# A change to a kernel

A Trainium2 kernel in raw Bass. Each change is traced through the code before it is run; then its result is given, and at the end why.

## The inputs

From the reference program:

~~~python
kernel_name = 'mk_gnn_preln_d1_gnn_r64_e48b2e'
_drawn_inputs = setup_inputs
def setup_inputs(seed: int=0):
    np.random.seed(seed)
    _w = jnp.asarray
    def _rec_inputs():
        import jax
        import jax.numpy as jnp
        _gk = jax.random.key(seed)
        x = -0.0005121 + 1.001 * jax.random.normal(jax.random.fold_in(_gk, 1), (100000, 64), jnp.float32)
        src = jax.random.randint(jax.random.fold_in(_gk, 2), (25000,), 0, 100000, jnp.int32)
        dst = jax.random.randint(jax.random.fold_in(_gk, 3), (25000,), 0, 100000, jnp.int32)
        _o = jnp.argsort(dst, stable=True)
        src = src[_o]
        dst = dst[_o]
        edge_attr_64 = -6.74381e-05 + 0.999835 * jax.random.normal(jax.random.fold_in(_gk, 11), (25000, 64), jnp.float32)
        return (x, src, dst, edge_attr_64)
    x, src, dst, edge_attr_64 = _rec_inputs()
    def _L0_gnn_setup():
        import jax, jax.numpy as jnp
        import numpy as np
        N_NODES = 50000
        N_EDGES = 1250000
        D_NODE = 64
        D_EDGE = 64
        M_OUT = 64
        U_OUT = 64
        key = jax.random.key(seed)
        k1, k2, k3, k4, k5, k6 = jax.random.split(key, 6)
        H = jax.random.normal(k1, (N_NODES, D_NODE), dtype=jnp.float32)
        Xe = jax.random.normal(k2, (N_EDGES, D_EDGE), dtype=jnp.float32)
        id_Xe = jax.random.randint(k3, (2, N_EDGES), 0, N_NODES, dtype=jnp.int64)
        M_W = jax.random.normal(k4, (M_OUT, D_NODE + D_EDGE), dtype=jnp.float32) * 0.05
        M_b = jnp.zeros((M_OUT,), dtype=jnp.float32)
        U_W = jax.random.normal(k5, (U_OUT, D_NODE + M_OUT), dtype=jnp.float32) * 0.05
        U_b = jnp.zeros((U_OUT,), dtype=jnp.float32)
        return {'H': H, 'Xe': Xe, 'id_Xe': id_Xe, 'M_W': M_W, 'M_b': M_b, 'U_W': U_W, 'U_b': U_b}
    _L0_gnn_all = _L0_gnn_setup()
    _L0_gnn_in = {k: v for k, v in _L0_gnn_all.items() if k in ('M_W', 'M_b', 'U_W', 'U_b')}
    del _L0_gnn_all
    return {'x': x, 'src': src, 'dst': dst, 'edge_attr_64': edge_attr_64, 'L0_gnn_M_W': _L0_gnn_in['M_W'], 'L0_gnn_M_b': _L0_gnn_in['M_b'], 'L0_gnn_U_W': _L0_gnn_in['U_W'], 'L0_gnn_U_b': _L0_gnn_in['U_b']}
def setup_inputs(seed=0):
    import zlib
    import numpy as np
    out = dict(_drawn_inputs(seed))
    spreads = {'L0_gnn_M_b': (0.0, 0.741), 'L0_gnn_U_b': (0.0, 0.1)}
    factors = {}
    for name, (base, spread) in spreads.items():
        noise = np.random.default_rng([zlib.crc32(name.encode()), seed]).standard_normal(out[name].shape)
        drawn = base * np.exp(spread * noise) if base else spread * noise
        out[name] = jnp.asarray(drawn.astype(out[name].dtype))
    for name, factor in factors.items():
        out[name] = (out[name] * factor).astype(out[name].dtype)
    return out
~~~

## The kernel

This version passes the check below. Parts that the changes do not touch are left out, as marked.

~~~python
import concourse.bass as bass
from concourse import mybir
from concourse.alu_op_type import AluOpType as ALU
from contextlib import ExitStack
F32 = mybir.dt.float32
I32 = mybir.dt.int32
ACT = mybir.ActivationFunctionType
AX = mybir.AxisListType
P = 128
D = 64
EPS = 1e-5
def gnn_kernel(nc, x, src, dst, edge_attr, M_W, M_b, U_W, U_b, out):
    N = x.shape[0]
    E = src.shape[0]
    G = 8
    GROUP = 2 * P
    CHUNK = G * GROUP
    CHUNKS = N // CHUNK
    HEAD = N - CHUNKS * CHUNK
    HEAD_G = HEAD // GROUP
    HEAD_P = (HEAD - HEAD_G * GROUP) // 2
    R = 2 * G
    HALF = R // 2 * D
    NX = 4
    PAIRS = CHUNKS // 2
    assert CHUNKS % NX == 0 and HEAD % 2 == 0
    J = 8
    BLOCK = P * J
    BLOCKS = -(-E // BLOCK)
    REST_P = (E - (BLOCKS - 1) * BLOCK) // J
    LAG = 3
    assert REST_P * J == E - (BLOCKS - 1) * BLOCK and BLOCKS % 2 == 1 and LAG % 2 == 1
    assert PAIRS - 1 + 2 == BLOCKS and (BLOCKS - LAG - 2) % 2 == 0
    HALF_AT, NODE_AT, YW = 2 * D, 2 * D + 1, 2 * D + 4
    WINDOW = 112
    TILES = -(-E // P)
    FAR = 1 << 20
    FINE = 200
    COARSE = E // FINE
    Q = (CHUNKS + 1) * G // 4
    assert COARSE * FINE == E and COARSE <= P and Q <= P
    ctx = ExitStack()
    with ctx:
        def sb(name, shape, dt=F32):
            return ctx.enter_context(nc.sbuf_tensor(name, shape, dt))
        given = []
        def sem(name, n=0):
            s = ctx.enter_context(nc.semaphore(name))
            if n:
                given.append((s, n))
            return s
        def over(s, n):
            return n + sum(g for t, g in given if t is s)
        messages = nc.dram_tensor("messages", [BLOCKS * BLOCK, YW], F32, kind="Internal").ap()
        table = nc.dram_tensor("table", [(CHUNKS + 1) * CHUNK, D], F32, kind="Internal").ap()
        first_dram = nc.dram_tensor("first_dram", [4 * Q], I32, kind="Internal").ap()
        column = sb("column", [P, P])
# ... lines 58 to 65 left out
        MH, ME, UH, UZ = range(4)
# ... lines 67 to 84 left out
        first_i = sb("first_i", [P, 4], I32)
        first_row = sb("first_row", [1, 4 * Q], I32)
        wide = sb("wide", [P, 4])
        unfit = sb("unfit", [P, 7])
# ... lines 89 to 101 left out
        res = [sb(f"res{k}", [P, R, D]) for k in range(2)]
# ... lines 103 to 112 left out
        hg = sb("hg", [P, J, D])
# ... lines 114 to 116 left out
        dev_g = sb("dev_g", [P, J])
        rdev_g = sb("rdev_g", [P, J])
        hgT = sb("hgT", [P, J * D])
        eaT = sb("eaT", [P, J * D])
# ... lines 121 to 133 left out
        bank = [ctx.enter_context(nc.psum_tensor(f"bank{k}", [P, 512], F32)) for k in range(8)]
# ... lines 135 to 150 left out
        next_loaded = sem("next_loaded")
        plan_const = sem("plan_const")
        plan_step = sem("plan_step")
        plan_cols = sem("plan_cols")
        plan_turned = sem("plan_turned")
        coarse_ready = sem("coarse_ready")
        fine_loaded = sem("fine_loaded")
        first_ready = sem("first_ready")
        first_stored = sem("first_stored")
        first_loaded = sem("first_loaded")
        unfit_ready = sem("unfit_ready")
        unfit_counted = sem("unfit_counted")
        general_ready = sem("general_ready")
        index_cleared = sem("index_cleared")
        index_loaded = [sem(f"index_loaded{k}") for k in range(2)]
        index_ready = sem("index_ready")
        numbers_ready = sem("numbers_ready")
        src_ready = sem("src_ready")
        ea_loaded = [sem(f"ea_loaded{k}") for k in range(2)]
        gathered = [sem(f"gathered{k}") for k in range(2)]
        g_total = sem("g_total")
        g_centred = sem("g_centred")
        g_squared = sem("g_squared")
        g_side = sem("g_side")
        g_number = sem("g_number")
        g_var = sem("g_var")
        g_dev = sem("g_dev")
        g_rdev = sem("g_rdev")
        g_h = sem("g_h")
        e_turned = sem("e_turned")
        h_turned = sem("h_turned", 1)
# ... lines 182 to 217 left out
        even_ready = sem("even_ready", 2)
# ... lines 219 to 221 left out
        stored = [sem(f"stored{k}", 16) for k in range(2)]
        def node_rows(t, begin):
            return t[bass.ds(begin, CHUNK), :].rearrange("(g p i) d -> p g (i d)", g=G, i=2)
        def by_group(tile):
            return tile[:].rearrange("p (g i) d -> p g (i d)", i=2)
        def spread(stat, n):
            return stat[:].unsqueeze(2).to_broadcast([P, n, D])
        def pair_of(tile, q):
            return tile[:, 2 * q:2 * q + 2, :].rearrange("p i d -> p (i d)")
        def edges(i, m):
            return 2 * i + m, m % 2, i + m // 2
        def chunk(i, m):
            return NX * i + m, m
        def turns(i, m):
            return i + m // NX
        def before(i, m):
            return 2 * i + m // 2
        def chunk_begin(i, m):
            return 0 if isinstance(i, int) and NX * i + m == CHUNKS else HEAD + (NX * i + m) * CHUNK
        def wait_alone(engine, s, value):
            engine.wait_ge(s, value)
            engine.sem_inc(went, 1)
        def both_ways(engine, fast, slow):
            engine.wait_ge(general_ready, 1)
            unfits = engine.value_load(general[0:1, 0:1], min_val=0, max_val=1)
            with engine.If(unfits == 0):
                fast()
            with engine.Else():
                slow()
        def blocks_alone(engine, step):
            with engine.Fori(0, (BLOCKS - LAG) // 2) as i:
                for k in range(2):
                    step(*edges(i, LAG + k))
        def pairs(engine, pair, windows):
            def block_of(i, m):
                there = windows and not (isinstance(i, int) and LAG + 2 * i + m // 2 >= BLOCKS)
                return edges(i, LAG + m // 2) if there else None
            pair(0, 0, block_of(0, 0), edges(0, LAG - 1) if windows else None, windows)
            loops = (BLOCKS - LAG - 1) // 2
            with engine.Fori(0, loops) as i:
                for m in (2, 4):
                    pair(i, m, block_of(i, m), block_of(i, m - 2), windows)
            for j in range(2 * loops + 1, PAIRS):
                pair(0, 2 * j, block_of(0, 2 * j), block_of(0, 2 * j - 2), windows)
            pair(0, CHUNKS, None, None, windows)
        block = ctx.enter_context(nc.Block())
        @block.sync
        def _(sp):
            for s, n in given:
                sp.sem_inc(s, n)
            def by_edge(dram, b, n, m=P):
                return dram[b * BLOCK:b * BLOCK + n * m * J].rearrange("(b p j) -> p b j", p=m, j=J)
            def load_edges(b, k, t, n=P):
                if t is not None:
                    wait_alone(sp, e_turned, b - 1)
                sp.dma_start(ea[k][:n, :, :], edge_attr[bass.ds(b * BLOCK, n * J), :].rearrange("(p j) d -> p j d", j=J)).then_inc(ea_loaded[k], 16)
            def load_numbers(dram, tile, k):
                b, n = ((0, LAG), (LAG, BLOCKS - 1 - LAG))[k]
                sp.dma_start(tile[:, b:b + n, :], by_edge(dram, b, n)).then_inc(index_loaded[k], 16)
                if k == 1:
                    sp.dma_start(tile[:REST_P, BLOCKS - 1:BLOCKS, :], by_edge(dram, BLOCKS - 1, 1, REST_P)).then_inc(index_loaded[1], 16)
            def load_x(n):
                sp.dma_start(by_group(xs[n]), node_rows(x, HEAD + n * CHUNK)).then_inc(x_loaded[n], 16)
            sp.wait_ge(index_cleared, 2)
            load_numbers(src, src_all, 0)
# ... lines 287 to 303 left out
            load_x(2)
            load_x(3)
            sp.dma_start(node_bias_row[:], U_b.rearrange("(a d) -> a d", a=1).to_broadcast([P, D])).then_inc(node_bias_loaded, 16)
            for k in range(NX):
                for h in (0, D):
                    sp.dma_start(win[k][WINDOW:WINDOW + 1, :, h:h + D],
                                 U_b.rearrange("(a b d) -> a b d", a=1, b=1).to_broadcast([1, G, D])).then_inc(bias_rows, 16)
            load_edges(3, 1, 1)
            sp.wait_ge(first_ready, 1)
            sp.dma_start(first_dram.rearrange("(q s) -> q s", s=4), first_i[:Q, :]).then_inc(first_stored, 16)
            sp.wait_ge(first_stored, 16)
            sp.dma_start(first_row[:], first_dram.rearrange("(a q) -> a q", a=1)).then_inc(first_loaded, 16)
            sp.wait_ge(first_loaded, 16)
            def load_windows(i, m):
                n, _ = chunk(i, m)
                _, starts = nc.values_load_multi_w_load_instructions(first_row[0:1, bass.ds(n * G, G)], engines=[sp.engine], min_val=0, max_val=E,
                                                                           skip_runtime_bounds_check_because="they count edges: 0 to E")
                if isinstance(i, int) and n == CHUNKS:
                    slots = (BLOCKS // 2 + 1, BLOCKS // 2)
                else:
                    slots = i + (m // 2 + 1) // 2 + 1, i + (m // 2 + 2) // 2
                for k in range(2):
                    wait_alone(sp, ys_stored[k], over(ys_stored[k], 16 * slots[k]))
                wait_alone(sp, pre_ready, over(pre_ready, 2 * (n - 3)))
                for g in range(G):
                    sp.dma_start(win[m % NX][:WINDOW, g, :], messages[bass.ds(starts[g], WINDOW), :]).then_inc(win_loaded[m % NX], 16)
            def fast():
                def edges_and_windows(i, m, next_block, last):
                    if next_block:
                        b, k, t = next_block
                        load_edges(b, k, t, REST_P if last else P)
                    load_windows(i, m)
                    load_windows(i, m + 1)
                sp.wait_ge(bias_rows, 16 * 2 * NX)
                loops = (BLOCKS - 1 - LAG - 2) // 2 - 1
                load_windows(0, 0)
                load_edges(*edges(0, LAG + 1))
                load_windows(0, 1)
                with sp.Fori(0, loops) as i:
                    for m in (2, 4):
                        edges_and_windows(i, m, edges(i, LAG + 1 + m // 2), False)
                for j in range(2 * loops + 1, PAIRS):
                    b = LAG + 1 + j
                    edges_and_windows(0, 2 * j, edges(0, b) if b < BLOCKS else None, b == BLOCKS - 1)
                load_windows(0, CHUNKS)
            def slow():
                load_edges(*edges(0, LAG + 1))
                with sp.Fori(0, (BLOCKS - LAG - 3) // 2) as i:
                    for k in range(2):
                        load_edges(*edges(i, LAG + 2 + k))
                for b in range(LAG + 2 + 2 * ((BLOCKS - LAG - 3) // 2), BLOCKS):
                    load_edges(*edges(0, b), REST_P if b == BLOCKS - 1 else P)
                sp.wait_ge(bias_ready, 1)
                for c in range(CHUNKS + 1):
                    sp.dma_start(table[c * CHUNK:(c + 1) * CHUNK, :].rearrange("(p r) d -> p (r d)", p=P), node_bias[:]).then_inc(table_filled, 16)
                sp.wait_ge(ys_stored[0], over(ys_stored[0], 16 * (BLOCKS // 2 + 1)))
                sp.wait_ge(ys_stored[1], over(ys_stored[1], 16 * (BLOCKS // 2)))
                sp.wait_ge(table_filled, 16 * (CHUNKS + 1))
                sp.dma_start(yt[:], messages[0:P, :]).then_inc(y_loaded, 16)
                with sp.Fori(1, TILES) as t:
                    wait_alone(sp, t_written, 16 * t)
                    sp.dma_start(yt[:], messages[bass.ds(t * P, P), :]).then_inc(y_loaded, 16)
                sp.wait_ge(t_written, 16 * TILES)
                sp.wait_ge(bias_rows, 16 * 2 * NX)
                def load_table(i, m):
                    n, _ = chunk(i, m)
                    wait_alone(sp, pre_ready, over(pre_ready, 2 * (n - 3)))
                    sp.dma_start(win[m % NX][:, :, 0:2 * D], node_rows(table, chunk_begin(i, m))).then_inc(win_loaded[m % NX], 16)
# ... lines 372 to 377 left out
        def _(pool):
# ... lines 379 to 382 left out
            nc.gpsimd.iota(row[:], pattern=[[0, 1]], base=0, channel_multiplier=1, allow_small_or_imprecise_dtypes=True).then_inc(const_ready, 1)
            nc.gpsimd.iota(begin_i[:], pattern=[[GROUP, 5]], base=HEAD, channel_multiplier=4 * GROUP).then_inc(plan_const, 1)
            nc.gpsimd.iota(allowed_i[:], pattern=[[0, 2]], base=0, channel_multiplier=1).then_inc(plan_const, 1)
            def gather(b, k, t, used=True):
                if used:
                    wait_alone(pool, gathered[k], 16 * J * t)
                nc.gpsimd.tensor_copy(src_i[k][:], src_all[:, b, :] if isinstance(b, int) else src_all[:, bass.ds(b, 1), :].rearrange("p b j -> p (b j)")).then_inc(src_ready, 1)
                if used:
                    wait_alone(pool, g_centred, b - 1)
                wait_alone(pool, src_ready, b + 1)
                for j in range(J):
                    pool.indirect_dma_start(out=xg[k][:, j, :], out_offset=None, in_=x[:, :],
                                            in_offset=bass.IndirectOffsetOnAxis(ap=src_i[k][:, j:j + 1], axis=0)).then_inc(gathered[k], 16)
            pool.wait_ge(index_loaded[0], 32)
            gather(*edges(0, 0), False)
# ... lines 398 to 400 left out
            for s in range(5):
                pool.indirect_dma_start(out=fine[:Q, s, :], out_offset=None, in_=dst.rearrange("(r c) -> r c", c=FINE),
                                        in_offset=bass.IndirectOffsetOnAxis(ap=coarse_i[:Q, s:s + 1], axis=0)).then_inc(fine_loaded, 16)
            gather(*edges(0, 2))
            pool.wait_ge(index_loaded[1], 64)
            gather(*edges(0, LAG))
            def scale(i, m):
                n, _ = chunk(i, m)
                pool.wait_ge(n_rdev, n + 1)
                nc.gpsimd.tensor_tensor(xc[m % 2][:], xc[m % 2][:], spread(rdev[m % 2], R), ALU.mult).then_inc(n_h, 1)
            def add_rows(i, m):
                pool.wait_ge(odd_relu, over(odd_relu, before(i, m) + 1))
                nc.gpsimd.tensor_tensor(res[1][:, G:R, :], res[1][:, G:R, :], xs[m % NX][:, G:R, :], ALU.add).then_inc(odd_added, 1)
            def pair(i, m, b, prev, windows):
                begins, ends = isinstance(i, int) and m == 0, isinstance(i, int) and m == CHUNKS
                if b and not (isinstance(i, int) and b[0] == BLOCKS - 1):
                    gather(*edges(i, LAG + 1 + m // 2))
                if begins:
                    return
                scale(i, m)
                add_rows(i, m - 1)
                if not ends:
                    scale(i, m + 1)
            def slow():
# ... lines 425 to 431 left out
                with pool.Fori(0, TILES) as t:
                    wait_alone(pool, y_read, t + 1)
                    pool.indirect_dma_start(out=t_old[:], out_offset=None, in_=table[:, :],
                                            in_offset=bass.IndirectOffsetOnAxis(ap=read_i[:], axis=0),
                                            bounds_check=N - 1, oob_is_err=False).then_inc(t_read, 16)
                    wait_alone(pool, t_summed, t + 1)
                    wait_alone(pool, y_write, t + 1)
                    pool.indirect_dma_start(out=table[:, :], out_offset=bass.IndirectOffsetOnAxis(ap=write_i[:], axis=0),
                                            in_=t_new[:], in_offset=None,
                                            bounds_check=N - 1, oob_is_err=False).then_inc(t_written, 16)
# ... lines 442 to 444 left out
        def _(dve):
# ... lines 446 to 457 left out
            def step(instruction):
                steps.append(instruction.then_inc(plan_step, 1))
                dve.wait_ge(plan_step, len(steps))
            def number_blocks(b, n):
                part = slice(b, b + n)
                step(nc.vector.tensor_single_scalar(half_i[:, part, :], dst_all[:, part, :], 1, ALU.logical_shift_right))
                step(nc.vector.tensor_single_scalar(odd_i[:, part, :], dst_all[:, part, :], 1, ALU.bitwise_and))
                step(nc.vector.tensor_copy(number_all[:, part, :, 0:1], half_i[:, part, :].unsqueeze(3)))
                step(nc.vector.tensor_copy(number_all[:, part, :, 1:2], dst_all[:, part, :].unsqueeze(3)))
                step(nc.vector.tensor_scalar(side_all[:, part, :, 0:1], odd_i[:, part, :].unsqueeze(3), -1.0, 1.0, ALU.mult, ALU.add))
                nc.vector.tensor_copy(side_all[:, part, :, 1:2], odd_i[:, part, :].unsqueeze(3)).then_inc(numbers_ready, 1)
            def edge_sum(b, k, t):
                dve.wait_ge(gathered[k], 16 * J * (t + 1))
                nc.vector.tensor_reduce(total_g[:], xg[k][:], AX.X, ALU.add).then_inc(g_total, 1)
            def edge_centre(b, k, t):
                dve.wait_ge(g_total, b + 1)
                dve.wait_ge(h_turned, over(h_turned, b))
                nc.vector.scalar_tensor_tensor(out=hg[:], in0=spread(total_g, J), scalar=-1.0 / D, in1=xg[k][:],
                                               op0=ALU.mult, op1=ALU.add).then_inc(g_centred, 1)
            def edge_variance(b, k, t):
                dve.wait_ge(g_squared, b + 1)
                nc.vector.tensor_reduce(var_g[:], sqg[:], AX.X, ALU.add).then_inc(g_var, 1)
            def edge_inverse(b, k, t):
                dve.wait_ge(g_dev, b + 1)
                nc.vector.reciprocal(rdev_g[:], dev_g[:]).then_inc(g_rdev, 1)
            def edge_scale(b, k, t):
                dve.wait_ge(g_rdev, b + 1)
                nc.vector.tensor_tensor(hg[:], hg[:], spread(rdev_g, J), ALU.mult).then_inc(g_h, 1)
            def edge_norm(b, k, t):
                for part in (edge_sum, edge_centre, edge_variance, edge_inverse, edge_scale):
                    part(b, k, t)
            def plan():
                dve.wait_ge(rows_loaded, 16)
                dve.wait_ge(plan_const, 2)
                nc.vector.tensor_copy(dcol[:COARSE, :], dst_rows[:COARSE, 0:1].to_broadcast([COARSE, P])).then_inc(plan_cols, 1)
                step(nc.vector.tensor_copy(begin[:], begin_i[:]))
                odd_q = Q - G // 4
                step(nc.vector.tensor_scalar(allowed[:], row[:], float(odd_q), -float(N), ALU.is_ge, ALU.mult))
                step(nc.vector.tensor_scalar(begin[:], begin[:], allowed[:], None, ALU.add))
                step(nc.vector.tensor_single_scalar(allowed_i[:], allowed_i[:], 2, ALU.logical_shift_right))
                step(nc.vector.tensor_copy(allowed[:], allowed_i[:, 0:1]))
                step(nc.vector.tensor_scalar(allowed[:], allowed[:], float(BLOCK), float(2 * BLOCK - WINDOW), ALU.mult, ALU.add))
                dve.wait_ge(plan_turned, 1)
                step(nc.vector.tensor_copy(row_starts[:, 0:COARSE], pb[:, 0:COARSE]))
                step(nc.vector.tensor_tensor(coarse_less[:], row_starts[:, 0:COARSE].unsqueeze(1).to_broadcast([P, 5, COARSE]),
                                             begin[:].unsqueeze(2).to_broadcast([P, 5, COARSE]), ALU.is_lt))
                step(nc.vector.tensor_reduce(coarse[:], coarse_less[:], AX.X, ALU.add))
                step(nc.vector.tensor_scalar(coarse[:], coarse[:], -1.0, 0.0, ALU.add, ALU.max))
                nc.vector.tensor_copy(coarse_i[:], coarse[:]).then_inc(coarse_ready, 1)
            def plan_end():
# ... lines 508 to 514 left out
                step(nc.vector.tensor_reduce(within[:Q], fine_less[:Q], AX.X, ALU.add))
                step(nc.vector.scalar_tensor_tensor(out=first[:Q], in0=coarse[:Q], scalar=float(FINE), in1=within[:Q], op0=ALU.mult, op1=ALU.add))
                nc.vector.tensor_copy(first_i[:Q], first[:Q, 0:4]).then_inc(first_ready, 1)
                step(nc.vector.tensor_scalar(unfit[:Q, 1:2], first[:Q, 3:4], allowed[:Q], None, ALU.is_gt))
                step(nc.vector.tensor_tensor(wide[:Q], first[:Q, 1:5], first[:Q, 0:4], ALU.subtract))
                step(nc.vector.tensor_scalar(unfit[:Q, 2:6], wide[:Q], float(WINDOW), None, ALU.is_gt))
                nc.vector.tensor_reduce(unfit_sum[:], unfit[:, 0:6], AX.X, ALU.max).then_inc(unfit_ready, 1)
            def sum_rows(i, m):
                n, _ = chunk(i, m)
                dve.wait_ge(x_loaded[m % NX], 16 * (turns(i, m) + 1))
                nc.vector.tensor_reduce(total[:], xs[m % NX][:], AX.X, ALU.add).then_inc(n_total, 1)
            def centre(i, m):
                n, _ = chunk(i, m)
                dve.wait_ge(n_total, n + 1)
                dve.wait_ge(n_turned, over(n_turned, 2 * n - 2))
                nc.vector.scalar_tensor_tensor(out=xc[m % 2][:], in0=spread(total, R), scalar=-1.0 / D, in1=xs[m % NX][:],
                                               op0=ALU.mult, op1=ALU.add).then_inc(n_centred, 1)
            def find_hits(i, m):
                n, _ = chunk(i, m)
                odd = isinstance(i, int) and n == CHUNKS
                dve.wait_ge(win_loaded[m % NX], 16 * G * (turns(i, m) + 1))
                dve.wait_ge(pre_ready, over(pre_ready, 2 * n - 2))
                dve.wait_ge(n_base, n + 1)
                nc.vector.scalar_tensor_tensor(out=hit[m % 2][:WINDOW], in0=slot[:WINDOW], scalar=0.0 if odd else base[:WINDOW, 0:1],
                                               in1=win[m % NX][:WINDOW, :, HALF_AT:HALF_AT + 1].to_broadcast([WINDOW, G, P]),
                                               op0=ALU.add, op1=ALU.is_equal).then_inc(hit_ready, 1)
            def move_base(i, m):
                n, _ = chunk(i, m)
                dve.wait_ge(hit_ready, n + 1)
                nc.vector.tensor_scalar(base[:], base[:], float(CHUNK // 2), None, ALU.add).then_inc(n_base, 1)
            def variance(i, m):
                n, _ = chunk(i, m)
                dve.wait_ge(n_squared, n + 1)
                nc.vector.tensor_reduce(var[:], sq[:], AX.X, ALU.add).then_inc(n_var, 1)
            def inverse(i, m):
                n, _ = chunk(i, m)
                dve.wait_ge(n_dev, n + 1)
                dve.wait_ge(n_h, over(n_h, n - 1))
                nc.vector.reciprocal(rdev[m % 2][:], dev[:]).then_inc(n_rdev, 1)
            def finish(i, m):
                n, k = chunk(i, m)[0], m % 2
                dve.wait_ge(stored[k], over(stored[k], 16 * before(i, m)))
                for h in range(2 - k):
                    dve.wait_ge(pre_ready, over(pre_ready, 2 * n + h + 1))
                    half = slice(h * G, (h + 1) * G)
                    nc.vector.scalar_tensor_tensor(out=res[k][:, half, :], in0=pre[k][h][:].rearrange("p (r d) -> p r d", d=D),
                                                   scalar=0.0, in1=xs[m % NX][:, half, :], op0=ALU.max, op1=ALU.add).then_inc(odd_ready if k else even_ready, 1)
            def invert_scale(n):
                inverse(0, n)
                dve.wait_ge(n_rdev, n + 1)
                nc.vector.tensor_tensor(xc[n][:], xc[n][:], spread(rdev[n], R), ALU.mult).then_inc(n_h, 1)
            plan()
            dve.wait_ge(index_loaded[0], 32)
# ... lines 568 to 570 left out
            edge_norm(*edges(0, 0))
            sum_rows(0, 0)
            centre(0, 0)
            variance(0, 0)
            invert_scale(0)
            edge_norm(*edges(0, 1))
            plan_end()
            sum_rows(0, 1)
            centre(0, 1)
            dve.wait_ge(unfit_counted, 1)
            nc.vector.tensor_scalar(general[:], pre[1][1][0:1, 0:1], 1.0, None, ALU.min).then_inc(general_ready, 1)
            edge_sum(*edges(0, 2))
            edge_centre(*edges(0, 2))
            variance(0, 1)
            edge_variance(*edges(0, 2))
            dve.wait_ge(index_loaded[1], 64)
            number_blocks(LAG, BLOCKS - LAG)
            edge_inverse(*edges(0, 2))
            edge_scale(*edges(0, 2))
            invert_scale(1)
            dve.wait_ge(const_ready, 3)
            def pair(i, m, b, prev, windows):
                begins, ends = isinstance(i, int) and m == 0, isinstance(i, int) and m == CHUNKS
                if not begins:
                    sum_rows(i, m)
                if b:
                    edge_sum(*b)
                if not begins:
                    centre(i, m)
                if b:
                    edge_centre(*b)
                if windows and not begins:
                    find_hits(i, m - 1)
                if not begins:
                    variance(i, m)
                if b:
                    edge_variance(*b)
                if windows and not begins:
                    move_base(i, m - 1)
                if not begins:
                    finish(i, m - 2)
                    inverse(i, m)
                if not begins and not ends:
                    sum_rows(i, m + 1)
                if b:
                    edge_inverse(*b)
                if not begins and not ends:
                    centre(i, m + 1)
                if b:
                    edge_scale(*b)
                if not begins:
                    finish(i, m - 1)
                if not begins and not ends:
                    variance(i, m + 1)
                if windows:
                    find_hits(i, m)
                if not begins and not ends:
                    inverse(i, m + 1)
                if windows and not ends:
                    move_base(i, m)
                if ends:
                    finish(i, m)
            def slow():
                dve.wait_ge(node_bias_loaded, 16)
                nc.vector.tensor_copy(node_bias[:].rearrange("p (r d) -> p r d", d=D),
                                      node_bias_row[:].unsqueeze(1).to_broadcast([P, R, D])).then_inc(bias_ready, 1)
                blocks_alone(dve, edge_norm)
                with dve.Fori(0, TILES) as t:
# ... lines 639 to 643 left out
                    dve.wait_ge(y_same, t + 1)
                    nc.vector.tensor_tensor(earlier[:], same[:], below[:], ALU.mult).then_inc(y_earlier, 1)
                    dve.wait_ge(y_earlier, t + 1)
                    nc.vector.tensor_reduce(n_before[:], earlier[:], AX.X, ALU.add).then_inc(y_before, 1)
                    dve.wait_ge(y_before, t + 1)
                    nc.vector.tensor_scalar(at_f[:], n_before[:], 0.0, float(FAR), ALU.is_gt, ALU.mult).then_inc(y_at, 1)
                    dve.wait_ge(y_at, t + 1)
                    nc.vector.tensor_tensor(write_i[:], at_f[:], yt[:, NODE_AT:NODE_AT + 1], ALU.add).then_inc(y_write, 1)
# ... lines 652 to 656 left out
                pairs(dve, pair, False)
            both_ways(dve, lambda: pairs(dve, pair, True), slow)
        @block.scalar
        def _(act):
            act.wait_ge(ident_ready, 9)
            act.wait_ge(bias_loaded, 32)
            def edge_square(b, k, t):
                act.wait_ge(g_centred, b + 1)
                nc.scalar.activation(sqg[:], hg[:], ACT.Square, scale=D ** -0.5).then_inc(g_squared, 1)
            def edge_features(b, k, t):
                act.wait_ge(e_turned, b + 1)
                nc.scalar.copy(eaT[:], pa[:, :]).then_inc(eaT_ready, 1)
            def edge_deviation(b, k, t):
                act.wait_ge(g_var, b + 1)
                nc.scalar.activation(dev_g[:], var_g[:], ACT.Sqrt, bias=eps_t[:]).then_inc(g_dev, 1)
            def edge_relu(b, k, t):
                act.wait_ge(h_turned, over(h_turned, b + 1))
                nc.scalar.activation(hgT[:], pa[:, :], ACT.Relu).then_inc(hgT_ready, 1)
            def edge_message(b, k, t):
                act.wait_ge(g_msg, b + 1)
                nc.scalar.activation(msgT[:], pa[:, :], ACT.Relu, bias=msg_bias[:]).then_inc(msgT_ready, 1)
            def edge_numbers(b, k, t):
                act.wait_ge(numbers_ready, 1 if isinstance(b, int) and b < LAG else 2)
                act.wait_ge(ys_stored[k], over(ys_stored[k], 16 * t))
                nc.scalar.copy(ys[k][:, :, HALF_AT:NODE_AT + 1], number_all[:, bass.ds(b, 1), :, :].rearrange("p b j c -> p (b j) c")).then_inc(g_number, 1)
                nc.scalar.copy(side[k][:], side_all[:, bass.ds(b, 1), :, :].rearrange("p b j c -> p (b j) c")).then_inc(g_side, 1)
            def edge_rows(b, k, t, s):
                if s == 0:
                    act.wait_ge(g_update, b + 1)
                    act.wait_ge(g_side, b + 1)
                for j in range(J):
                    done = nc.scalar.activation(ys[k][:, j, s * D:(s + 1) * D], pb[:, j * D:(j + 1) * D], ACT.Identity, scale=side[k][:, j, s:s + 1])
                done.then_inc(ys_ready, 1)
            def edge_store(b, k, t):
                act.wait_ge(ys_ready, over(ys_ready, 2 * b + 2))
                act.wait_ge(g_number, b + 1)
                act.dma_start(messages[bass.ds(b * BLOCK, BLOCK), :].rearrange("(p j) d -> p j d", j=J), ys[k][:]).then_inc(ys_stored[k], 16)
            def edge_copies(b, k, t):
                for part in (edge_features, edge_square, edge_deviation, edge_relu, edge_message):
                    part(b, k, t)
                edge_numbers(b, k, t)
                for s in range(2):
                    edge_rows(b, k, t, s)
                edge_store(b, k, t)
            def square(i, m):
                n, _ = chunk(i, m)
                act.wait_ge(n_centred, n + 1)
                act.wait_ge(n_var, over(n_var, n))
                nc.scalar.activation(sq[:], xc[m % 2][:], ACT.Square, scale=D ** -0.5).then_inc(n_squared, 1)
            def deviation(i, m):
                n, _ = chunk(i, m)
                act.wait_ge(n_var, over(n_var, n + 1))
                nc.scalar.activation(dev[:], var[:], ACT.Sqrt, bias=eps_t[:]).then_inc(n_dev, 1)
            def relu(i, m):
                n, _ = chunk(i, m)
                act.wait_ge(pre_ready, over(pre_ready, 2 * (n - 1)))
                for h in range(2):
                    act.wait_ge(n_turned, over(n_turned, 2 * n + h + 1))
                    nc.scalar.activation(hT[m % 2][:, h, :], turned[h][:], ACT.Relu).then_inc(hT_ready, 1)
            def last_relu(i, m):
                n, _ = chunk(i, m)
                act.wait_ge(stored[1], over(stored[1], 16 * before(i, m)))
                act.wait_ge(pre_ready, over(pre_ready, 2 * n + 2))
                nc.scalar.activation(res[1][:, G:R, :], pre[1][1][:].rearrange("p (r d) -> p r d", d=D), ACT.Relu).then_inc(odd_relu, 1)
            def store(i, m):
                n, _ = chunk(i, m)
                if m % 2:
                    act.wait_ge(odd_ready, over(odd_ready, before(i, m) + 1))
                    act.wait_ge(odd_added, before(i, m) + 1)
                else:
                    act.wait_ge(even_ready, over(even_ready, 2 * before(i, m) + 2))
                act.dma_start(node_rows(out, chunk_begin(i, m)), by_group(res[m % 2])).then_inc(stored[m % 2], 16)
                if not (isinstance(i, int) and n + NX > CHUNKS):
                    act.dma_start(by_group(xs[m % NX]), node_rows(x, chunk_begin(i, m + NX))).then_inc(x_loaded[m % NX], 16)
            b0, b1, b2 = (edges(0, b) for b in range(LAG))
            edge_features(*b0)
            edge_square(*b0)
            edge_deviation(*b0)
            edge_relu(*b0)
            square(0, 0)
            deviation(0, 0)
            edge_message(*b0)
            edge_square(*b1)
            edge_deviation(*b1)
            edge_features(*b1)
            edge_relu(*b1)
            edge_numbers(*b0)
            edge_rows(*b0, 0)
            edge_rows(*b0, 1)
            edge_store(*b0)
            edge_message(*b1)
            edge_numbers(*b1)
            relu(0, 0)
            square(0, 1)
            edge_rows(*b1, 0)
            edge_square(*b2)
            deviation(0, 1)
            edge_rows(*b1, 1)
            edge_deviation(*b2)
            edge_store(*b1)
            edge_features(*b2)
            edge_relu(*b2)
            def pair(i, m, b, prev, windows):
                begins, ends = isinstance(i, int) and m == 0, isinstance(i, int) and m == CHUNKS
                if begins and windows:
                    edge_square(*b)
                    edge_deviation(*b)
                    edge_message(*prev)
                    edge_features(*b)
                    edge_relu(*b)
                    edge_numbers(*prev)
                    edge_rows(*prev, 0)
                    edge_rows(*prev, 1)
                    edge_store(*prev)
                    edge_message(*b)
                    return
                if not begins:
                    square(i, m)
                if prev:
                    edge_numbers(*prev)
                if b:
                    edge_square(*b)
                if prev:
                    edge_rows(*prev, 0)
                if not begins:
                    deviation(i, m)
                if b:
                    edge_deviation(*b)
                if not begins:
                    relu(i, m - 1)
                if prev:
                    edge_rows(*prev, 1)
                if not begins:
                    store(i, m - 2)
                if not begins and not ends:
                    square(i, m + 1)
                if b:
                    edge_features(*b)
                if prev:
                    edge_store(*prev)
                if b:
                    edge_relu(*b)
                if not begins:
                    last_relu(i, m - 1)
                if not begins and not ends:
                    deviation(i, m + 1)
                if not begins:
                    relu(i, m)
                    store(i, m - 1)
                if b:
                    edge_message(*b)
            def store_odd():
                act.wait_ge(even_ready, over(even_ready, 2 * (CHUNKS // 2) + 2))
                act.dma_start(out[0:HEAD_G * GROUP, :].rearrange("(g p i) d -> p g (i d)", g=HEAD_G, i=2),
                              by_group(res[0])[:, 0:HEAD_G, :]).then_inc(stored[0], 16)
                act.dma_start(out[HEAD_G * GROUP:HEAD, :].rearrange("(p i) d -> p (i d)", i=2),
                              by_group(res[0])[:HEAD_P, HEAD_G, :]).then_inc(stored[0], 16)
                act.wait_ge(stored[0], over(stored[0], 16 * (CHUNKS // 2 + 2)))
                act.wait_ge(stored[1], over(stored[1], 16 * (CHUNKS // 2)))
            def fast():
                pairs(act, pair, True)
                store_odd()
            def slow():
                edge_message(*b2)
                edge_numbers(*b2)
                edge_rows(*b2, 0)
                edge_rows(*b2, 1)
                edge_store(*b2)
                blocks_alone(act, edge_copies)
                pairs(act, pair, False)
                store_odd()
            both_ways(act, fast, slow)
        @block.tensor
        def _(pe):
# ... lines 831 to 839 left out
            def edge_turn_features(b, k, t):
                pe.wait_ge(ea_loaded[k], 16 * (t + 1))
                pe.wait_ge(msgT_ready, over(msgT_ready, b))
                for q in range(J // 2):
                    done = nc.tensor.transpose(pa[:, q * P:(q + 1) * P], pair_of(ea[k], q), ident[:])
                done.then_inc(e_turned, 1)
            def edge_turn_rows(b, k, t):
                pe.wait_ge(g_h, b + 1)
                pe.wait_ge(eaT_ready, b + 1)
                for q in range(J // 2):
                    done = nc.tensor.transpose(pa[:, q * P:(q + 1) * P], pair_of(hg, q), ident[:])
                done.then_inc(h_turned, 1)
            def edge_message(b, k, t):
                pe.wait_ge(hgT_ready, b + 1)
                nc.tensor.matmul(pa[:, :], weight[:, MH, :], hgT[:], start=True, stop=False)
                nc.tensor.matmul(pa[:, :], weight[:, ME, :], eaT[:], start=False, stop=True).then_inc(g_msg, 1)
            def edge_update(b, k, t):
                pe.wait_ge(msgT_ready, over(msgT_ready, b + 1))
                pe.wait_ge(ys_ready, over(ys_ready, 2 * b))
                for q in range(J // 2):
                    done = nc.tensor.matmul(pb[:, q * P:(q + 1) * P], msgT[:, q * P:(q + 1) * P], weight[:, UZ, :], start=True, stop=True)
                done.then_inc(g_update, 1)
            def edge_products(b, k, t):
                for part in (edge_turn_features, edge_turn_rows, edge_message, edge_update):
                    part(b, k, t)
            def turn_rows(i, m):
                n, _ = chunk(i, m)
                pe.wait_ge(n_h, over(n_h, n + 1))
                for h in range(2):
                    pe.wait_ge(hT_ready, over(hT_ready, 2 * n - 1 + h))
                    for q in range(G // 2):
                        done = nc.tensor.transpose(turned[h][:, q * P:(q + 1) * P], pair_of(xc[m % 2], h * G // 2 + q), ident[:])
                    done.then_inc(n_turned, 1)
            def products(i, m, windows):
                n, _ = chunk(i, m)
                if windows:
# ... lines 876 to 878 left out
                for h in range(2):
# ... lines 880 to 883 left out
                    else:
                        pe.wait_ge(even_ready, over(even_ready, 2 * before(i, m) - 1 + h))
                    for q in range(G // 2):
                        g = h * G // 2 + q
# ... lines 888 to 891 left out
                        else:
                            done = nc.tensor.matmul(part, ident[:], win[m % NX][:, g, 0:2 * D], start=False, stop=True)
                    done.then_inc(pre_ready, 1)
            edge_products(*edges(0, 0))
            turn_rows(0, 0)
# ... lines 897 to 906 left out
            edge_update(*edges(0, 2))
            def pair(i, m, b, prev, windows):
                begins, ends = isinstance(i, int) and m == 0, isinstance(i, int) and m == CHUNKS
                if b:
                    edge_turn_features(*b)
                if not begins:
                    products(i, m - 1, windows)
                if b:
                    edge_turn_rows(*b)
                if not begins:
                    turn_rows(i, m)
                if b:
                    edge_message(*b)
                products(i, m, windows)
                if b:
                    edge_update(*b)
                if not begins and not ends:
                    turn_rows(i, m + 1)
            def slow():
                blocks_alone(pe, edge_products)
                with pe.Fori(0, TILES) as t:
                    pe.wait_ge(y_cols, t + 1)
                    nc.tensor.transpose(pa[:, 0:P], dcol[:], ident[:]).then_inc(y_rows, 1)
                    pe.wait_ge(y_same, t + 1)
                    nc.tensor.matmul(pb[:, 0:2 * D], same[:], yt[:, 0:2 * D], start=True, stop=True).then_inc(y_sum, 1)
                pairs(pe, pair, False)
            both_ways(pe, lambda: pairs(pe, pair, True), slow)
_INS = ["x", "src", "dst", "edge_attr_64", "L0_gnn_M_W", "L0_gnn_M_b", "L0_gnn_U_W", "L0_gnn_U_b"]
def kernel(**inputs):
# ... lines 936 to 940 left out
    for name in _INS:
        a = _np.ascontiguousarray(inputs[name])
        arrays[f"in_{name}"] = a
        args.append(nc.dram_tensor(f"in_{name}", a.shape, mybir.dt.from_np(a.dtype), kind="ExternalInput").ap())
    out = nc.dram_tensor("out_dram", inputs["x"].shape, F32, kind="ExternalOutput").ap()
# ... lines 946 to 949 left out
~~~

## The check

Each version is built for the chip and then run in the instruction-level simulator with its race detector on. The run must end, and the outputs must be finite and agree with the reference within bounds. A version can fail by a data race, a semaphore race, a deadlock, NaN or inf, wrong values, a read of memory that it has not written, or a refusal by the build. The simulator fills memory that was never written with NaN and refuses most reads of bytes that still belong to an earlier tile.

## Change 1, to the kernel above

~~~diff
--- before.py
+++ after.py
@@ -480,11 +480,8 @@
             def edge_inverse(b, k, t):
                 dve.wait_ge(g_dev, b + 1)
                 nc.vector.reciprocal(rdev_g[:], dev_g[:]).then_inc(g_rdev, 1)
-            def edge_scale(b, k, t):
-                dve.wait_ge(g_rdev, b + 1)
-                nc.vector.tensor_tensor(hg[:], hg[:], spread(rdev_g, J), ALU.mult).then_inc(g_h, 1)
             def edge_norm(b, k, t):
-                for part in (edge_sum, edge_centre, edge_variance, edge_inverse, edge_scale):
+                for part in (edge_sum, edge_centre, edge_variance, edge_inverse):
                     part(b, k, t)
             def plan():
                 dve.wait_ge(rows_loaded, 16)
@@ -586,7 +583,6 @@
             dve.wait_ge(index_loaded[1], 64)
             number_blocks(LAG, BLOCKS - LAG)
             edge_inverse(*edges(0, 2))
-            edge_scale(*edges(0, 2))
             invert_scale(1)
             dve.wait_ge(const_ready, 3)
             def pair(i, m, b, prev, windows):
@@ -610,14 +606,11 @@
                 if not begins:
                     finish(i, m - 2)
                     inverse(i, m)
+                if b:
+                    edge_inverse(*b)
                 if not begins and not ends:
                     sum_rows(i, m + 1)
-                if b:
-                    edge_inverse(*b)
-                if not begins and not ends:
                     centre(i, m + 1)
-                if b:
-                    edge_scale(*b)
                 if not begins:
                     finish(i, m - 1)
                 if not begins and not ends:
@@ -669,6 +662,11 @@
             def edge_deviation(b, k, t):
                 act.wait_ge(g_var, b + 1)
                 nc.scalar.activation(dev_g[:], var_g[:], ACT.Sqrt, bias=eps_t[:]).then_inc(g_dev, 1)
+            def edge_scale(b, k, t):
+                act.wait_ge(g_rdev, b + 1)
+                for j in range(J):
+                    done = nc.scalar.activation(hg[:, j, :], hg[:, j, :], ACT.Identity, scale=rdev_g[:, j:j + 1])
+                done.then_inc(g_h, 1)
             def edge_relu(b, k, t):
                 act.wait_ge(h_turned, over(h_turned, b + 1))
                 nc.scalar.activation(hgT[:], pa[:, :], ACT.Relu).then_inc(hgT_ready, 1)
@@ -692,7 +690,7 @@
                 act.wait_ge(g_number, b + 1)
                 act.dma_start(messages[bass.ds(b * BLOCK, BLOCK), :].rearrange("(p j) d -> p j d", j=J), ys[k][:]).then_inc(ys_stored[k], 16)
             def edge_copies(b, k, t):
-                for part in (edge_features, edge_square, edge_deviation, edge_relu, edge_message):
+                for part in (edge_features, edge_square, edge_deviation, edge_scale, edge_relu, edge_message):
                     part(b, k, t)
                 edge_numbers(b, k, t)
                 for s in range(2):
@@ -732,12 +730,14 @@
             edge_features(*b0)
             edge_square(*b0)
             edge_deviation(*b0)
+            edge_scale(*b0)
             edge_relu(*b0)
             square(0, 0)
             deviation(0, 0)
             edge_message(*b0)
             edge_square(*b1)
             edge_deviation(*b1)
+            edge_scale(*b1)
             edge_features(*b1)
             edge_relu(*b1)
             edge_numbers(*b0)
@@ -755,21 +755,10 @@
             edge_deviation(*b2)
             edge_store(*b1)
             edge_features(*b2)
+            edge_scale(*b2)
             edge_relu(*b2)
             def pair(i, m, b, prev, windows):
                 begins, ends = isinstance(i, int) and m == 0, isinstance(i, int) and m == CHUNKS
-                if begins and windows:
-                    edge_square(*b)
-                    edge_deviation(*b)
-                    edge_message(*prev)
-                    edge_features(*b)
-                    edge_relu(*b)
-                    edge_numbers(*prev)
-                    edge_rows(*prev, 0)
-                    edge_rows(*prev, 1)
-                    edge_store(*prev)
-                    edge_message(*b)
-                    return
                 if not begins:
                     square(i, m)
                 if prev:
@@ -784,6 +773,8 @@
                     edge_deviation(*b)
                 if not begins:
                     relu(i, m - 1)
+                if b:
+                    edge_scale(*b)
                 if prev:
                     edge_rows(*prev, 1)
                 if not begins:
~~~

### Trace

1. The diff in order.
 - `edge_scale` leaves the Vector queue. It was `tensor_tensor` on `hg` with `rdev_g`, waiting `g_rdev` and incrementing `g_h`. `edge_norm` loses its fifth part.
 - The Vector prelude loses `edge_scale(*edges(0, 2))`.
 - In the Vector `pair`, `edge_inverse(*b)` moves ahead of `sum_rows(i, m + 1)`, and `edge_scale(*b)` goes.
 - The Scalar queue gains `edge_scale`: eight `Identity` activations in place on `hg[:, j, :]`, with scale `rdev_g[:, j:j + 1]`; the eighth increments `g_h`.
 - `edge_copies` gains it after `edge_deviation`.
 - The Scalar prelude gains it for b0, b1 and b2.
 - The Scalar `pair` loses its branch `if begins and windows:`, which touched `msgT_ready`, `ys`, `ys_ready`, `ys_stored`, `eaT`, `hgT` and `sqg`.
 - The Scalar `pair` gains `edge_scale(*b)` after `relu(i, m - 1)`.

2. Constants: N=100000, CHUNK=8·256=2048, CHUNKS=48, HEAD=1696, PAIRS=24, BLOCK=1024, BLOCKS=25, REST_P=53, LAG=3. The asserts agree: 24-1+2=25, and 25-3-2=20 is even.

3. Operands of the new instruction: `hg` is [128, 8, 64] in SBUF, so `hg[:, j, :]` is [128, 64]; `rdev_g[:, j:j + 1]` is [128, 1] in SBUF. The Trainium skill's page on ScalarE allows a [128,1] per-partition pointer operand as scale, applied before the function. `edge_rows` already has the same form with `side[k][:, j, s:s + 1]`. The operand shapes and memories match what the engine takes.

4. Is `hg` still being read by `edge_square` when the Scalar engine overwrites it? `edge_scale` waits `g_rdev >= b + 1`. That increment follows `edge_inverse`, which waits `g_dev`; the deviation waits `g_var`, and `edge_variance` waits `g_squared >= b + 1`, which comes from the completed square. Closed by `act.wait_ge(g_rdev, b + 1)`.

5. Does one increment on the eighth activation cover the other seven? The skill's tensor-engine page gives ScalarE a strict FIFO queue, and the PSUM page says engine-attached updates fire on completion. PE waits `pe.wait_ge(g_h, b + 1)` before transposing `hg`. The next write of `hg` is `edge_centre` of block b+1, after `dve.wait_ge(h_turned, over(h_turned, b))` with its own b, i.e. after block b was transposed. The next write of `rdev_g`, `edge_inverse` of b+1, sits behind that `edge_centre` through `g_squared`, `g_var` and `g_dev`. So both buffers are guarded.

6. Scalar prelude, block 0: `edge_scale(*b0)` waits `g_rdev` 1. Vector's `edge_norm(*edges(0, 0))` reaches `edge_inverse` after `g_dev` 1, which `edge_deviation(*b0)` gave just before. It goes through; `g_h`=1, then PE turns the rows and `edge_relu(*b0)` follows.

7. Block 1: `edge_scale(*b1)` waits `g_rdev` 2. Vector first needs `variance(0, 0)` and `invert_scale(0)`, fed by `square(0, 0)` and `deviation(0, 0)`, both earlier on the Scalar queue. Then `edge_norm(*edges(0, 1))` needs `g_squared` 2 and `g_dev` 2, also earlier. No cycle is visible here.

8. Block 2: `edge_scale(*b2)` waits `g_rdev` 3. Vector passes `variance(0, 1)` (needs `n_squared` 2 from `square(0, 1)`), `edge_variance` (needs `g_squared` 3) and `edge_inverse` (needs `g_dev` 3). All their Scalar sources precede it. `edge_features(*b2)` waits `e_turned` 3, and PE's `edge_turn_features` for b=2 waits `msgT_ready` at 2 plus what is given, met by the messages of b0 and b1. Part of the PE prelude is left out; it ends with the printed `edge_update(*edges(0, 2))`.

9. What work did the removed branch carry? It called `edge_message(*prev)` with `prev = edges(0, LAG - 1)`, which is block 2. Does another line do that work? The Scalar prelude calls `edge_message(*b0)` and `edge_message(*b1)` and ends with `edge_relu(*b2)`. The general body of `pair` calls `edge_message(*b)` only, and b there is block 3 in the first pair. `slow` has its own `edge_message(*b2)`. `fast` has only `pairs(act, pair, True)` and `store_odd()`. So after the change no message activation for block 2 exists on the fast path.

10. Which path is taken? A group of 256 nodes gets on average 25000·256/100000 = 64 edges, with a spread near 8, so `WINDOW` = 112 is about six spreads away. The other printed test is `first[:, 3:4]` against `(q >> 2)·1024 + 1936`. At q=3 group 15 starts near edge 424 + 960 = 1384, and the pattern repeats every 1024 edges, leaving about 552 spare against a spread below 80. Some of `plan_end` is left out, but by the printed tests the drawn edges fit, so `unfits == 0` and `fast` runs.

11. First trip of the Scalar `pair(0, 0, edges(0, 3), edges(0, 2), True)` after the change. `begins` is true, so `square` is skipped. `edge_numbers` of block 2 (b=2, k=0, t=1) waits `numbers_ready` 1 and the first store of `ys[0]`, both supplied. `edge_square` of block 3 waits `g_centred` 4; Vector's `edge_centre` needs three row transposes done, and block 2's is done since `edge_relu(*b2)` waited for it. Next is `edge_rows(*prev, 0)`, with s=0: `act.wait_ge(g_update, b + 1)`, so `g_update >= 3`.

12. Who raises `g_update` to 3? Only `edge_update` of block 2 on PE. It first executes `pe.wait_ge(msgT_ready, over(msgT_ready, b + 1))`, which is 3 plus the given amount. `msgT_ready` is incremented by `edge_message` on the Scalar queue; its declaration is left out, but `over` adds exactly what `given` adds, so three real messages are needed and two have been issued. The third would be block 3's, at the end of this same `pair`, behind the blocked wait.

13. Could block 3's message get there first? The Scalar queue stands at `edge_rows(*prev, 0)`, and PE stands in its prelude, before its own `both_ways`. PE waits for Scalar, Scalar waits for PE, and neither has another source. The loop is closed on every schedule.

14. Remaining places: the moved `edge_inverse` in the Vector `pair` waits only `g_dev`, supplied by `edge_deviation(*b)` in the same Scalar pair before `edge_scale(*b)`. A middle trip, `pair(i, 2)`, has `relu(i, 1)` ahead of the scale, waiting for `turn_rows` issued at the end of PE's earlier pair. No further fault there, and the run does not reach it.

15. Weighing: the move of the scaling itself is ordered in every place tested. The deletion of the first-pair branch takes block 2's message off the fast path, and `g_update >= 3` against `msgT_ready` at its third message is a cycle met on every schedule. The forecast is a hang in the first fast pair, before any node row is stored; the only escape would be the slow path, which these inputs should not take.

Verdict before the run: it deadlocks (chance of passing: 3 in 100).

### Result

The version deadlocked.

~~~text
DeadlockException: Deadlock detected!
simulate(): machine quiescent with 7 timeline(s) still parked — deadlock:
  Core 0: PE waits for ACT, ACT waits for PE.
  The program has branches, so an instruction said to be still to come may never run.
  Core 0: PE is stuck at I-4462 (EventSemaphore, just before kernel.py:851): msgT_ready (Sem150) is 3 and must be >= 4. ACT I-3320 (Activation, kernel.py:675) would add 1, but comes 30 instructions after I-3284, where ACT is stuck; 6 more instructions would add to it.
  Core 0: ACT is stuck at I-3284 (EventSemaphore, just before kernel.py:686): g_update (Sem151) is 2 and must be >= 3. PE I-4466 (Matmult, kernel.py:851) would add 1, but comes 4 instructions after I-4462, where PE is stuck; 6 more instructions would add to it.
  Core 0: PL is stuck at I-2012 (TensorTensor, kernel.py:410): n_rdev (Sem183) is 2 and must be >= 3. DVE I-2550 (Reciprocal, kernel.py:550) would add 1, but comes 29 instructions after I-2471, where DVE is stuck; 21 more instructions would add to it.
  Core 0: DVE is stuck at I-2471 (Reciprocal, kernel.py:482): g_dev (Sem142) is 3 and must be >= 4. ACT I-3294 (Activation, kernel.py:664) would add 1, but comes 9 instructions after I-3284, where ACT is stuck; 5 more instructions would add to it.
  Core 0: SP is stuck at I-266 (EventSemaphore, just before kernel.py:277): e_turned (Sem145) is 3 and must be >= 4. PE I-4484 (Matmult, kernel.py:835) would add 1, but comes 13 instructions after I-4462, where PE is stuck; 5 more instructions would add to it.
~~~

## Trying a fix

Steps 9, 12 and 13 already found it. PE at line 851 needs `msgT_ready` 4, one given plus three messages, and has 3; ACT at line 686 needs `g_update` 3 and has 2. The repair must issue block 2's message in `fast`, as `slow` already does.

~~~diff
--- before.py
+++ after.py
@@ -806,4 +806,5 @@
                 act.wait_ge(stored[1], over(stored[1], 16 * (CHUNKS // 2)))
             def fast():
+                edge_message(*b2)
                 pairs(act, pair, True)
                 store_odd()
~~~

`edge_message(*b2)` waits only `g_msg` 3, whose inputs `hgT` and `eaT` come from the prelude. It brings `msgT_ready` to 4, so `edge_update` of block 2 can answer `edge_rows(*prev, 0)`. The first pair then follows the order of the later ones, where the scale of block b stands after its deviation and `relu(i, m - 1)`. Printed waits show no second cycle. The remaining risk is a hazard in a later pair or in left-out lines, which seems small. Chance of passing: 88 in 100.

The patched version passed the check.

The pass confirms the cause and the patch cures it: `edge_message(*b2)` in `fast` supplies the missing increment, and the scaling stays on the Scalar queue. The later pairs ran with the moved scaling. Block 2's message now stands ahead of block 3's square and deviation, which the deleted branch issued first. `slow` has its own call, and these inputs do not exercise it; the patched version was not run on a chip.

## Why change 1 failed

The deciding rule is in the code: every block needs one message activation on the path taken, ahead of any wait that depends on it. Before the change, the first-pair branch kept it by calling `edge_message(*prev)` before `edge_rows(*prev, 0)`. The moved scaling is not in the cycle. A chip would be harmed too, by the code: each queue holds its wait in front of the increment that the other waits for, so the kernel hangs.

The trace in hindsight. The decisive work is step 9, with steps 11 to 13 closing the loop. Step 10's path guess rested on partly unprinted `plan_end`; the failing run settles it, because `slow` issues `edge_message(*b2)` before its rows and would not stop at `g_update` 2. Step 12 left the given amount open; the message makes it 1. Step 8 leaned on an unprinted part of the PE prelude; `e_turned` and `g_dev` at 3 show that block 2's turn and deviation ran. Step 14 names the wrong source for the trip with `i` = 0: PE's first pair skips `turn_rows(i, m + 1)` under `not begins`, so the turn of chunk 1 must come from the PE prelude, part of which is left out. From `i` = 1 on, the end of PE's earlier pair supplies it. Step 14's later trips were beyond the failing run's reach; the patched version ran them and passed.

To carry over. When a special first-trip branch is deleted from a software-pipelined kernel, list each call it made, for the earlier block and for the current one, and find another line on the same path that makes it before any wait that depends on it.
